# A change to a kernel

A Trainium2 kernel in Tile for eight cores. Each change is traced through the code before it is run; then its result is given, and at the end why.

## The reference

~~~python
import numpy as np
import jax
import jax.numpy as jnp
def _softmax(x, axis=-1):
    return jax.nn.softmax(x, axis=axis)
def _gelu(x):
    return jax.nn.gelu(x, approximate=True)
def _silu(x):
    return jax.nn.silu(x)
def _sigmoid(x):
    return jax.nn.sigmoid(x)
def _layernorm(x, axis=-1, eps=1e-05):
    m = jnp.mean(x, axis=axis, keepdims=True)
    v = jnp.var(x, axis=axis, keepdims=True)
    return (x - m) / jnp.sqrt(v + eps)
def _scatter_add(tgt, idx, src, axis=0):
    return tgt.at[idx].add(src)
def _segment_sum(src, seg, n):
    return jax.ops.segment_sum(src, seg, n)
kernel_name = 'mk_adj_ffn_d1_adj_r2_12a894'
def setup_float32(seed: int=0):
    np.random.seed(seed)
    _w = jnp.asarray
    def _rec_inputs():
        import jax
        import jax.numpy as jnp
        _gk = jax.random.key(0)
        x = -0.0005207 + 1.001 * jax.random.normal(jax.random.fold_in(_gk, 1), (4096, 128), jnp.float32)
        _a = jax.random.bernoulli(jax.random.fold_in(_gk, 2), 0.00195312, (4096, 4096))
        _af = _a.astype(jnp.float32)
        adj = _af
        return (x, adj)
    x, adj = _rec_inputs()
    def _L0_gnn_setup():
        import jax, jax.numpy as jnp
        import numpy as np
        N, M, D = (4096, 4096, 128)
        GAMMA = 0.1
        NEG = -9000000000000000.0
        XAVIER_GAIN = 1.414
        key = jax.random.key(0)
        k1, k2, k3, k4, k5 = jax.random.split(key, 5)
        input1 = jax.random.normal(k1, (N, D), dtype=jnp.float32)
        input2 = jax.random.normal(k2, (M, D), dtype=jnp.float32)
        adj = (jax.random.uniform(k3, (N, M)) < 0.004).astype(jnp.float32)
        std = XAVIER_GAIN * float(np.sqrt(2.0 / (D + 1)))
        a1 = jax.random.normal(k4, (D, 1), dtype=jnp.float32) * std
        a2 = jax.random.normal(k5, (D, 1), dtype=jnp.float32) * std
        return {'input1': input1, 'input2': input2, 'adj': adj, 'a1': a1, 'a2': a2}
    _L0_gnn_all = _L0_gnn_setup()
    _L0_gnn_in = {k: v for k, v in _L0_gnn_all.items() if k in ('input2', 'a1', 'a2')}
    del _L0_gnn_all
    def _L0_ffn_setup():
        import jax, jax.numpy as jnp
        import numpy as np
        IN_CH = 128
        OUT_CH = 128
        key = jax.random.key(0)
        kx, kw, kb = jax.random.split(key, 3)
        x = jax.random.normal(kx, (8, 2048, IN_CH), dtype=jnp.float32)
        bound = 1.0 / np.sqrt(IN_CH)
        weight = jax.random.uniform(kw, (OUT_CH, IN_CH), dtype=jnp.float32, minval=-bound, maxval=bound)
        bias = jax.random.uniform(kb, (OUT_CH,), dtype=jnp.float32, minval=-bound, maxval=bound)
        return {'x': x, 'weight': weight, 'bias': bias}
    _L0_ffn_all = _L0_ffn_setup()
    _L0_ffn_in = {k: v for k, v in _L0_ffn_all.items() if k in ('weight', 'bias')}
    del _L0_ffn_all
    return {'x': x, 'adj': adj, 'L0_gnn_input2': _L0_gnn_in['input2'], 'L0_gnn_a1': _L0_gnn_in['a1'], 'L0_gnn_a2': _L0_gnn_in['a2'], 'L0_ffn_weight': _L0_ffn_in['weight'], 'L0_ffn_bias': _L0_ffn_in['bias']}
def reference_float32(x, adj, L0_gnn_input2, L0_gnn_a1, L0_gnn_a2, L0_ffn_weight, L0_ffn_bias):
    import jax
    import jax.numpy as jnp
    def _L0_gnn_ref(input1, input2, adj, a1, a2):
        import jax, jax.numpy as jnp
        import numpy as np
        N, M, D = (4096, 4096, 128)
        GAMMA = 0.1
        NEG = -9000000000000000.0
        XAVIER_GAIN = 1.414
        e = input1 @ a1 + (input2 @ a2).T
        e = jnp.where(e > 0, e, 0.2 * e)
        att = jnp.where(adj > 0, e, NEG)
        att = jax.nn.softmax(att, axis=1)
        deg = jnp.sum(adj, axis=1, keepdims=True)
        att = att * deg
        att = GAMMA * att + (1.0 - GAMMA) * adj
        return att @ input2
    def _L0_ffn_ref(x, weight, bias):
        import jax, jax.numpy as jnp
        import numpy as np
        IN_CH = 128
        OUT_CH = 128
        return jnp.einsum('bsi,oi->bso', x, weight) + bias
    x = x + _L0_gnn_ref(_layernorm(x, axis=-1), L0_gnn_input2, adj, L0_gnn_a1, L0_gnn_a2)
    x = x + _L0_ffn_ref(_layernorm(x, axis=-1)[None], L0_ffn_weight, L0_ffn_bias)[0]
    return x
_drawn_inputs = setup_float32
def setup_float32(seed=0):
    import zlib
    import numpy as np
    out = dict(_drawn_inputs(seed))
    spreads = {}
    factors = {'L0_ffn_bias': 3.466}
    for name, (base, spread) in spreads.items():
        noise = np.random.default_rng([zlib.crc32(name.encode()), seed]).standard_normal(out[name].shape)
        drawn = base * np.exp(spread * noise) if base else spread * noise
        out[name] = jnp.asarray(drawn.astype(out[name].dtype))
    for name, factor in factors.items():
        out[name] = (out[name] * factor).astype(out[name].dtype)
    return out
def setup_inputs():
    return {k: jnp.asarray(v).astype(jnp.bfloat16) for k, v in setup_float32(0).items()}
def reference(**inputs):
    out = reference_float32(**{k: v.astype(jnp.float32) for k, v in inputs.items()})
    return jax.tree.map(lambda v: v.astype(jnp.bfloat16), out)
~~~

## The kernel

This version passes the check below.

~~~python
import math
import concourse.bass as bass
import concourse.tile as tile
from concourse import mybir
from concourse.masks import make_identity
BF = mybir.dt.bfloat16
F32 = mybir.dt.float32
I32 = mybir.dt.int32
ALU = mybir.AluOpType
ACT = mybir.ActivationFunctionType
AX = mybir.AxisListType
ET = mybir.EngineType
PSUM = bass.MemoryType.PSUM
N_IT = 4
N_JT = 32
LOG_SCALE = 72.0 * math.log(2.0)
LN_EPS = 1e-5
T_LIMIT = 20.0
RHO_LIMIT = 2.0 ** 25
NEG_BIG = -3.0e38
DEN_TINY = 2.0 ** -110
SETS = (range(0, 7), range(7, 12), range(12, 16), range(16, 21), range(21, 26), range(26, 32))
D1, P, D2, A, D3, E = SETS
N_EA, N_EP = 2, 1
CUT = 16
def input_shard_spec():
    return {
        "x": (("core_a", "core_b", "hbm"), None),
        "adj": (("core_a", "core_b", "hbm"), None),
    }
def kernel(tc, ins, outs):
    nc = tc.nc
    x, adj, vin = ins["x"], ins["adj"], ins["L0_gnn_input2"]
    a1, a2, wf, bias = ins["L0_gnn_a1"], ins["L0_gnn_a2"], ins["L0_ffn_weight"], ins["L0_ffn_bias"]
    out = outs[0]
    with (
        tc.tile_pool(name="const", bufs=1) as cp,
        tc.tile_pool(name="big", bufs=1) as bp,
        tc.tile_pool(name="work", bufs=2) as wp,
        tc.tile_pool(name="dram", bufs=1, space=bass.MemoryType.DRAM) as dp,
        tc.tile_pool(name="tp", bufs=2, space=PSUM) as tpp,
        tc.tile_pool(name="acc", bufs=1, space=PSUM) as accp,
        tc.tile_pool(name="misc", bufs=1, space=PSUM) as mp,
        tc.manual_schedule(engines={ET.PE, ET.DVE, ET.Activation, ET.SP, ET.Pool}),
    ):
        nc.scalar.preload_act_table_set("natural_log_exp_and_others")
        xs = cp.tile([128, N_IT, 128], BF, name="xs")
        nc.sync.dma_start(out=xs[:], in_=x[:, :].rearrange("(t p) d -> p t d", p=128))
        a1s = cp.tile([128, 1], BF, name="a1s")
        a2s = cp.tile([128, 1], BF, name="a2s")
        nc.scalar.dma_start(out=a1s[:], in_=a1[:, :])
        nc.scalar.dma_start(out=a2s[:], in_=a2[:, :])
        ws = cp.tile([128, 128], BF, name="ws")
        nc.scalar.dma_start(out=ws[:], in_=wf[:, :])
        bs = cp.tile([1, 128], BF, name="bs")
        nc.scalar.dma_start(out=bs[:], in_=bias[:].rearrange("(a d) -> a d", a=1))
        vT = [bp.tile([128, 1, 2048], BF, name=f"vT{h}") for h in range(2)]
        for h in range(2):
            nc.sync.dma_start_transpose(out=vT[h][:], in_=vin[h * 2048:(h + 1) * 2048, :])
        PIECES = {it: ((0, CUT), (CUT, N_JT)) for it in range(N_IT)}
        aTt = {}
        for it in range(N_IT):
            for lo, hi in PIECES[it]:
                aTt[it, lo] = bp.tile([128, hi - lo, 128], BF, name=f"aT{it}_{lo}")
                nc.sync.dma_start_transpose(out=aTt[it, lo][:], in_=adj[it * 128:(it + 1) * 128, lo * 128:hi * 128])
        def aT(it, lo, hi):
            for a, b in PIECES[it]:
                if a <= lo and hi <= b:
                    return aTt[it, a][:, lo - a:hi - a, :]
        warm = cp.tile([128, 128], BF, name="warm")
        nc.vector.memset(warm[:], -1.0)
        ones = cp.tile([128, 512], BF, name="ones")
        nc.vector.memset(ones[:], 1.0)
        nls = cp.tile([128, 1], F32, name="nls")
        nc.vector.memset(nls[:], -LOG_SCALE)
        epsc = cp.tile([128, 1], F32, name="epsc")
        nc.vector.memset(epsc[:], LN_EPS)
        tiny = cp.tile([128, 1], F32, name="tiny")
        nc.vector.memset(tiny[:], 1e-30)
        tinyd = cp.tile([128, 1], F32, name="tinyd")
        nc.vector.memset(tinyd[:], DEN_TINY * 2.0 ** 40)
        ident = cp.tile([128, 128], BF, name="ident")
        make_identity(nc, ident[:])
        identf = cp.tile([128, 128], F32, name="identf")
        make_identity(nc, identf[:])
        va = []
        for g in range(4):
            vg = bp.tile([128, 8, 130], BF, name=f"va{g}")
            nc.gpsimd.memset(vg[:, :, 128:130], 1.0)
            va.append(vg)
        wm = accp.tile([128, 512], F32, name="wm", tag="acc2")
        def spin(n):
            for _ in range(n):
                nc.tensor.matmul(wm[:, 0:128], lhsT=warm[:], rhs=warm[:], start=True, stop=True)
        spin(21)
        ea = cp.tile([128, N_JT], F32, name="ea")
        eb = cp.tile([128, N_JT], F32, name="eb")
        t_all = cp.tile([128, N_JT], F32, name="t_all")
        t2 = cp.tile([128, N_JT], F32, name="t2")
        tps = mp.tile([128, N_JT], F32, name="tps", tag="m")
        tvs, accs = {}, {}
        def v_cols(jt):
            return vT[jt // 16][:, 0, (jt % 16) * 128:(jt % 16) * 128 + 128]
        def v_dot(g):
            for jt in range(g * 8, g * 8 + 8):
                nc.tensor.matmul(tps[:, jt:jt + 1], lhsT=v_cols(jt), rhs=a2s[:],
                                 start=(jt == 0), stop=(jt % 8 == 7), skip_group_check=True)
        def v_back(g, bs=range(8)):
            if g not in tvs:
                tvs[g] = tpp.tile([128, 1024], BF, name="tv", tag="tp")
            for b in bs:
                nc.tensor.transpose(tvs[g][:, b * 128:(b + 1) * 128], v_cols(g * 8 + b), ident[:])
        def v_aug(g, eng=None):
            src = tvs[g][:].rearrange("p (b d) -> p b d", b=8)
            if eng is None:
                nc.scalar.activation(va[g][:, :, 0:128], src, ACT.Copy)
            else:
                eng.tensor_copy(out=va[g][:, :, 0:128], in_=src)
        def v_exp(lo, hi):
            hs = slice(lo, hi)
            nc.scalar.activation(ea[:, hs], tps[:, hs], ACT.Exp, bias=nls[:])
            nc.scalar.activation(eb[:, hs], tps[:, hs], ACT.Exp, bias=nls[:], scale=0.2)
        def product(it, jts, lhs, reg, first, last):
            if it not in accs:
                accs[it] = accp.tile([128, 512], F32, name=f"acc{it}", tag=f"acc{it}")
            for jt in jts:
                nc.tensor.matmul(accs[it][:, reg * 256:reg * 256 + 129], lhsT=lhs(jt),
                                 rhs=va[jt // 8][:, jt % 8, 0:129],
                                 start=(first and jt == 0), stop=(last and jt == N_JT - 1), skip_group_check=True)
        LO, HI = range(0, CUT), range(CUT, N_JT)
        def agg(it, jts=range(N_JT)):
            product(it, jts, lambda jt: aT(it, jt, jt + 1)[:, 0, :], 0, True, True)
        st = cp.tile([128, N_IT, 6], F32, name="st")
        mv = cp.tile([128, N_IT, 2], F32, name="mv")
        rs = cp.tile([128, N_IT], F32, name="rs")
        sc = cp.tile([128, 2, N_IT], F32, name="sc")
        sb = cp.tile([128, 2, N_IT], BF, name="sb")
        xT = cp.tile([128, 512], BF, name="xT")
        rho = cp.tile([128, 512], BF, name="rho")
        chk = cp.tile([128, 2], F32, name="chk")
        xmb = cp.tile([128, N_IT, 128], F32, name="xmb")
        x0 = cp.tile([128, N_IT, 128], F32, name="x0")
        us = [bp.tile([128, len(r), 512], BF, name=f"u{r[0]}") for r in SETS]
        def u(jt):
            for r, t in zip(SETS, us):
                if jt in r:
                    return t[:, jt - r[0], :]
        def upper(eng, jts):
            for jt in jts:
                eng.tensor_scalar(out=u(jt), in0=rho[:], scalar1=ea[:, jt:jt + 1], scalar2=eb[:, jt:jt + 1],
                                  op0=ALU.mult, op1=ALU.max)
        def upper_act(jts):
            lrs = [wp.tile([128, 512], F32, name="lr", bufs=4) for _ in jts]
            for jt, lr in zip(jts, lrs):
                nc.scalar.activation(lr[:], sp[:], ACT.Relu, bias=t_all[:, jt:jt + 1])
            for jt, lr in zip(jts, lrs):
                nc.scalar.activation(u(jt), lr[:], ACT.Exp, scale=0.8, bias=t2[:, jt:jt + 1])
        misc = accp.tile([128, 512], F32, name="misc", tag="acc3")
        bb = cp.tile([128, 128], F32, name="bb")
        wT = cp.tile([128, 128], BF, name="wT")
        tx = tpp.tile([128, 1024], BF, name="tx", tag="tp")
        for t in range(N_IT):
            nc.tensor.transpose(tx[:, t * 128:(t + 1) * 128], xs[:, t, :], ident[:])
        nc.tensor.matmul(misc[:, 260:261], lhsT=warm[:], rhs=a1s[:], start=True, stop=True)
        for t in range(N_IT):
            nc.vector.bn_stats(out=st[:, t, :], in_=xs[:, t, :])
        for t in range(N_IT):
            nc.vector.bn_aggr(out=mv[:, t, :], in_=st[:, t, :])
        nc.scalar.activation(xT[:], tx[:, 0:512], ACT.Copy)
        nc.scalar.activation(rs[:], mv[:, :, 1], ACT.Ln, bias=epsc[:])
        nc.scalar.activation(rs[:], rs[:], ACT.Exp, scale=-0.5)
        spin(7)
        for t in range(N_IT):
            nc.tensor.matmul(misc[:, 256 + t:257 + t], lhsT=xT[:, t * 128:(t + 1) * 128], rhs=a1s[:], start=True, stop=True)
        spin(6)
        wst = cp.tile([128, 1], F32, name="wst")
        wc = cp.tile([128, 128], BF, name="wc")
        nc.scalar.activation(wc[:], ws[:], ACT.Copy, scale=1.0 / 128.0, accum_out=wst[:])
        nc.gpsimd.tensor_scalar(out=wc[:], in0=ws[:], scalar1=wst[:], scalar2=None, op0=ALU.subtract)
        nc.vector.scalar_tensor_tensor(out=sc[:, 0, :], in0=mv[:, :, 0], scalar=misc[:, 260:261], in1=misc[:, 256:260],
                                       op0=ALU.mult, op1=ALU.add)
        nc.vector.tensor_tensor(out=sc[:, 1, :], in0=sc[:, 0, :], in1=rs[:], op=ALU.mult)
        nc.vector.tensor_tensor(out=sb[:, 0, :], in0=sc[:, 0, :], in1=rs[:], op=ALU.mult)
        nc.vector.tensor_tensor(out=sb[:, 1, :], in0=sc[:, 1, :], in1=sb[:, 0, :], op=ALU.subtract)
        def center(eng, its):
            for it in its:
                eng.tensor_scalar(out=x0[:, it, :], in0=xs[:, it, :], scalar1=mv[:, it, 0:1], scalar2=None,
                                  op0=ALU.subtract)
        def mean_bias(its):
            for it in its:
                nc.gpsimd.tensor_scalar(out=xmb[:, it, :], in0=bb[:], scalar1=mv[:, it, 0:1], scalar2=None,
                                        op0=ALU.add)
        v_dot(0)
        v_back(0)
        v_exp(0, 8)
        sp = mp.tile([128, 512], F32, name="sp", tag="sp")
        for h in range(2):
            for t in range(N_IT):
                nc.tensor.matmul(sp[:, t * 128:(t + 1) * 128], lhsT=sb[:, h, t:t + 1].broadcast_to([128, 128]),
                                 rhs=ident[:], start=(h == 0 and t == 0), stop=(h == 1), skip_group_check=True)
        v_dot(1)
        nc.tensor.matmul(misc[:, 128:256], lhsT=ones[0:1, 0:128], rhs=bs[:], start=True, stop=True)
        v_aug(0, nc.vector)
        center(nc.vector, range(0, 2))
        v_back(1)
        nc.scalar.activation(rho[:], sp[:], ACT.Exp, scale=0.8, accum_out=chk[:, 0:1])
        v_aug(1)
        v_dot(2)
        v_dot(3)
        v_back(2)
        okc = cp.tile([128, 2], BF, name="okc")
        flag = cp.tile([1, 1], I32, name="flag")
        upper(nc.vector, range(0, 2))
        nc.vector.tensor_reduce(out=chk[:, 1:2], in_=tps[:], axis=AX.X, op=ALU.max, apply_absolute_value=True)
        upper(nc.vector, range(2, 3))
        nc.vector.tensor_scalar(out=okc[:, 0:1], in0=chk[:, 1:2], scalar1=T_LIMIT, scalar2=None, op0=ALU.is_le)
        nc.vector.scalar_tensor_tensor(out=okc[:, 1:2], in0=chk[:, 0:1], scalar=RHO_LIMIT, in1=okc[:, 0:1],
                                       op0=ALU.is_le, op1=ALU.mult)
        v_exp(8, 32)
        nc.scalar.activation(t_all[:], tps[:], ACT.Copy)
        v_back(3)
        nc.tensor.matmul(misc[0:1, 0:1], lhsT=okc[:, 1:2], rhs=ones[:, 0:1], start=True, stop=True)
        upper(nc.gpsimd, P)
        upper(nc.gpsimd, E[N_EA:N_EA + N_EP])
        upper(nc.vector, range(3, 4))
        nc.vector.tensor_scalar(out=flag[:], in0=misc[0:1, 0:1], scalar1=127.5, scalar2=None, op0=ALU.is_lt)
        upper(nc.vector, D1[4:])
        nc.vector.tensor_scalar(out=t2[:], in0=t_all[:], scalar1=0.2, scalar2=-LOG_SCALE, op0=ALU.mult, op1=ALU.add)
        agg(0, LO)
        tw = tpp.tile([128, 1024], BF, name="tw", tag="tp")
        nc.tensor.transpose(tw[:, 0:128], wc[:], ident[:])
        v_aug(2)
        nc.scalar.activation(bb[:], misc[:, 128:256], ACT.Copy)
        v_aug(3)
        mean_bias(range(0, 2))
        upper_act(A[:2])
        upper_act(A[2:])
        nc.scalar.activation(wT[:], tw[:, 0:128], ACT.Copy)
        upper_act(E[:N_EA])
        unsafe = nc.values_load(flag[0:1, 0:1], engines=[ET.DVE, ET.SP, ET.Activation], min_val=0, max_val=1)
        with tc.If(unsafe > 0):
            t_dram = dp.tile([4096], F32, name="t_dram")
            m_dram = dp.tile([512], F32, name="m_dram")
            with tc.tile_pool(name="slow", bufs=1) as fp:
                nc.sync.dma_start(out=t_dram[:].rearrange("(c p) -> p c", p=128), in_=t_all[:])
                s_bc = fp.tile([128, 512], F32, name="s_bc")
                nc.scalar.activation(s_bc[:], sp[:], ACT.Copy)
                t_bc = fp.tile([128, 1024], F32, name="t_bc")
                rows = fp.tile([128, 1024], BF, name="rows")
                pen = fp.tile([128, 1024], F32, name="pen")
                mt = fp.tile([128, N_IT, 4], F32, name="mt")
                for g in range(4):
                    gs = slice(g * 1024, (g + 1) * 1024)
                    nc.sync.dma_start(out=t_bc[:], in_=t_dram[gs].rearrange("(a n) -> a n", a=1).broadcast_to([128, 1024]))
                    for it in range(N_IT):
                        nc.sync.dma_start(out=rows[:], in_=adj[it * 128:(it + 1) * 128, gs])
                        nc.vector.tensor_scalar(out=pen[:], in0=rows[:], scalar1=0.0, scalar2=NEG_BIG,
                                                op0=ALU.is_le, op1=ALU.mult)
                        nc.vector.tensor_tensor(out=pen[:], in0=pen[:], in1=t_bc[:], op=ALU.add)
                        nc.vector.tensor_reduce(out=mt[:, it, g:g + 1], in_=pen[:], axis=AX.X, op=ALU.max)
                mt2 = fp.tile([128, N_IT], F32, name="mt2")
                nc.vector.tensor_reduce(out=mt2[:], in_=mt[:], axis=AX.X, op=ALU.max)
                nc.sync.dma_start(out=m_dram[:].rearrange("(t p) -> p t", p=128), in_=mt2[:])
                m = fp.tile([128, 512], F32, name="m")
                nc.sync.dma_start(out=m[:], in_=m_dram[:].rearrange("(a n) -> a n", a=1).broadcast_to([128, 512]))
                nc.vector.tensor_tensor(out=m[:], in0=m[:], in1=s_bc[:], op=ALU.add)
                nc.vector.scalar_tensor_tensor(out=m[:], in0=m[:], scalar=0.2, in1=m[:], op0=ALU.mult, op1=ALU.max)
                for jt in range(N_JT):
                    z = fp.tile([128, 512], F32, name="z")
                    nc.vector.tensor_scalar(out=z[:], in0=s_bc[:], scalar1=t_all[:, jt:jt + 1], scalar2=None, op0=ALU.add)
                    nc.vector.scalar_tensor_tensor(out=z[:], in0=z[:], scalar=0.2, in1=z[:], op0=ALU.mult, op1=ALU.max)
                    nc.vector.tensor_tensor(out=z[:], in0=z[:], in1=m[:], op=ALU.subtract)
                    nc.vector.tensor_scalar(out=z[:], in0=z[:], scalar1=0.0, scalar2=-200.0, op0=ALU.min, op1=ALU.max)
                    nc.scalar.activation(z[:], z[:], ACT.Exp, bias=nls[:])
                    nc.vector.tensor_copy(out=u(jt), in_=z[:])
        ys, qs = {}, {}
        def epi_y(it):
            qs[it] = wp.tile([128, 2], F32, name="q", bufs=4)
            ys[it] = wp.tile([128, 128], F32, name="y", bufs=4)
            if it == N_IT - 1:
                nc.vector.scalar_tensor_tensor(out=ys[it][:], in0=accs[it][:, 0:128], scalar=0.9, in1=x0[:, it, :],
                                               op0=ALU.mult, op1=ALU.add)
            else:
                nc.scalar.activation(ys[it][:], accs[it][:, 0:128], ACT.Copy, scale=0.9)
            last = it == N_IT - 1
            if not last:
                epi_q(it)
        def epi_q(it):
            last = it == N_IT - 1
            nc.scalar.activation(qs[it][:, 0:1], accs[it][:, 128:129], ACT.Ln, scale=0.1 * (1.0 if last else 2.0 ** 40),
                                 bias=tiny[:])
            if last:
                nc.scalar.activation(qs[it][:, 0:1], qs[it][:, 0:1], ACT.Exp, scale=-1.0)
        def epi_yx(it):
            nc.gpsimd.tensor_tensor(out=ys[it][:], in0=ys[it][:], in1=x0[:, it, :], op=ALU.add)
        mine = bp.tile([128, N_IT, 128], BF, name="mine")
        every = bp.tile([128, N_IT, 1024], BF, name="every")
        w = [bp.tile([128, N_JT, 128], BF, name=f"w{it}") for it in range(N_IT)]
        def weights(it, lo, hi):
            for r, t in zip(SETS, us):
                if lo in r:
                    nc.vector.tensor_tensor(out=w[it][:, lo:hi, :], in0=aT(it, lo, hi),
                                            in1=t[:, lo - r[0]:hi - r[0], it * 128:(it + 1) * 128], op=ALU.min)
        def att(it, jts):
            product(it, jts, lambda jt: w[it][:, jt, :], 1, False, True)
        zs, rss, svs, zTs = {}, {}, {}, {}
        incs = []
        def epi_c(it):
            q, den = qs[it], accs[it][:, 384:385]
            if it < N_IT - 1:
                nc.scalar.activation(q[:, 1:2], den, ACT.Ln, bias=tinyd[:], scale=2.0 ** 40)
                nc.scalar.activation(q[:, 1:2], q[:, 1:2], ACT.Exp, scale=-1.0, bias=q[:, 0:1])
            else:
                nc.vector.tensor_scalar(out=q[:, 1:2], in0=den, scalar1=DEN_TINY, scalar2=q[:, 0:1],
                                        op0=ALU.max, op1=ALU.mult)
                nc.vector.reciprocal(out=q[:, 1:2], in_=q[:, 1:2])
        def epi_z(it):
            z = zs[it] = wp.tile([128, 128], F32, name="z", bufs=4)
            if it < 2:
                cn = wp.tile([128, 128], F32, name="cn")
                nc.scalar.activation(cn[:], accs[it][:, 256:384], ACT.Copy, scale=qs[it][:, 1:2])
                nc.gpsimd.tensor_tensor(out=z[:], in0=cn[:], in1=ys[it][:], op=ALU.add)
            else:
                nc.vector.scalar_tensor_tensor(out=z[:], in0=accs[it][:, 256:384], scalar=qs[it][:, 1:2],
                                               in1=ys[it][:], op0=ALU.mult, op1=ALU.add)
        def epi_x(it):
            nc.gpsimd.tensor_tensor(out=xmb[:, it, :], in0=zs[it][:], in1=xmb[:, it, :], op=ALU.add)
        def epi_bn(it):
            svs[it] = wp.tile([128, 8], F32, name="sv", bufs=4)
            nc.vector.bn_stats(out=svs[it][:, 0:6], in_=zs[it][:])
        def epi_ag(it):
            nc.vector.bn_aggr(out=svs[it][:, 6:8], in_=svs[it][:, 0:6])
        def epi_t(it):
            t = tpp.tile([128, 512], F32, name="zT", tag="tp")
            nc.tensor.transpose(t[:, 0:128], zs[it][:], identf[:])
            zTs[it] = wp.tile([128, 128], BF, name="zTs", bufs=4)
            if it < N_IT - 1:
                nc.scalar.activation(zTs[it][:], t[:, 0:128], ACT.Copy)
            else:
                nc.vector.tensor_copy(out=zTs[it][:], in_=t[:, 0:128])
        def epi_r(it):
            r = rss[it] = wp.tile([128, 1], F32, name="rr", bufs=4)
            nc.scalar.activation(r[:], svs[it][:, 7:8], ACT.Ln, bias=epsc[:])
            nc.scalar.activation(r[:], r[:], ACT.Exp, scale=-0.5)
        def epi_f(it):
            nc.tensor.matmul(accs[it][:, 0:128], lhsT=zTs[it][:], rhs=wT[:], start=True, stop=True)
        def wts(it, r):
            weights(it, r[0], r[-1] + 1)
        def step(it, r):
            wts(it, r)
            att(it, r)
        def upper_safe(r):
            with tc.If(unsafe == 0):
                upper(nc.vector, r)
        step(0, D1[:3])
        step(0, D1[3:])
        agg(0, HI)
        upper_safe(D2)
        step(0, D2)
        upper_safe(D3)
        agg(1, LO)
        step(1, D1)
        step(1, D2)
        step(0, D3)
        agg(1, HI)
        step(1, D3)
        step(0, A)
        step(1, A)
        agg(2, LO)
        step(0, P)
        step(1, P)
        epi_y(0)
        epi_yx(0)
        epi_y(1)
        epi_yx(1)
        center(nc.gpsimd, range(2, N_IT))
        upper_safe(E[N_EA + N_EP:])
        agg(2, HI)
        epi_y(2)
        epi_yx(2)
        step(0, E)
        epi_c(0)
        epi_z(0)
        epi_x(0)
        step(1, E)
        epi_c(1)
        epi_z(1)
        epi_x(1)
        step(2, D1)
        step(2, P)
        step(2, D2)
        step(2, A)
        agg(3, LO)
        step(2, D3)
        wts(2, E)
        wts(3, D1)
        wts(3, P)
        epi_bn(0)
        epi_ag(0)
        epi_bn(1)
        epi_ag(1)
        epi_r(0)
        epi_r(1)
        agg(3, HI)
        epi_t(0)
        epi_t(1)
        att(2, E)
        epi_f(0)
        epi_f(1)
        with tc.collective(replica_groups=[list(range(8))], shared_outs=[every[:]], sems=N_IT) as cc:
            def epi_o(it):
                if it == 2:
                    fr = wp.tile([128, 128], F32, name="fr")
                    nc.scalar.activation(fr[:], accs[it][:, 0:128], ACT.Copy, scale=rss[it][:])
                    nc.gpsimd.tensor_tensor(out=mine[:, it, :], in0=fr[:], in1=xmb[:, it, :], op=ALU.add)
                else:
                    nc.vector.scalar_tensor_tensor(out=mine[:, it, :], in0=accs[it][:, 0:128], scalar=rss[it][:],
                                                   in1=xmb[:, it, :], op0=ALU.mult, op1=ALU.add)
                incs.append(cc.remote_dma_broadcast_einops(every[:, it], mine[:, it], remote_sem=cc.sems[it],
                                                           repeat="R (a b) f -> S (R a) (b f)", sizes={"a": 16, "b": 8}))
            wts(3, D2)
            epi_y(3)
            wts(3, A)
            epi_o(0)
            epi_o(1)
            mean_bias(range(2, N_IT))
            epi_q(3)
            epi_c(2)
            att(3, D1)
            att(3, P)
            att(3, D2)
            att(3, A)
            step(3, D3)
            wts(3, E)
            epi_z(2)
            epi_x(2)
            epi_bn(2)
            epi_ag(2)
            epi_t(2)
            epi_r(2)
            att(3, E)
            epi_f(2)
            epi_o(2)
            epi_c(3)
            epi_z(3)
            epi_x(3)
            epi_bn(3)
            epi_ag(3)
            epi_r(3)
            epi_t(3)
            epi_f(3)
            epi_o(3)
            for it in range(N_IT):
                cc.wait_inc(cc.sems[it], incs[it], acquire=[every[:, it]])
                nc.sync.dma_start(out=out[:, :].rearrange("(r t a b) d -> t r a (b d)", r=8, a=16, b=8)[it],
                                  in_=every[:, it])
~~~

## The check

Each version is built for the chip and then run in the instruction-level simulator with its race detector on. The run must end, and the outputs must be finite and agree with the reference within bounds. A version can fail by a data race, a semaphore race, a deadlock, NaN or inf, wrong values, a read of memory that it has not written, or a refusal by the build. The simulator fills memory that was never written with NaN and refuses most reads of bytes that still belong to an earlier tile. Tile gives a tile its slot at its first write; tiles of one tag take their slots in the order in which the code first writes them, while other ready work may be reordered; a deadlock over slots is found when the kernel is built. The race detector takes semaphore waits and drains, with what follows from them, as order. Queue order serves between TensorE's matmuls and transposes, except in the row-tile case below; on another engine it does not order a compute instruction's write after an earlier compute instruction's read, whatever the distance. It also counts as data races, when nothing orders them, two engines on one PSUM bank and 32-partition quadrant, reads included; two matmuls from different row tiles of one tiling mode into one bank and quadrant; and two Pool instructions in which different Q7 cores both read or both write the same 16 partitions, the cores being counted from each operand's start partition. A wait on an engine's compute instruction covers its earlier compute instructions. Most reads of SBUF or PSUM bytes last written under another tensor's name are refused, padding included.

## Change 1, to the kernel above

~~~diff
--- before.py
+++ after.py
@@ -19,9 +19,9 @@
 RHO_LIMIT = 2.0 ** 25
 NEG_BIG = -3.0e38
 DEN_TINY = 2.0 ** -110
-SETS = (range(0, 7), range(7, 12), range(12, 16), range(16, 21), range(21, 26), range(26, 32))
-D1, P, D2, A, D3, E = SETS
-N_EA, N_EP = 2, 1
+SETS = (range(0, 7), range(7, 10), range(10, 14), range(14, 16), range(16, 20), range(20, 24), range(24, 32))
+D1, P1, A1, D2, P2, A2, D3 = SETS
+X_HI, X_LO = 1.109375, 1.0 / 0.9 - 1.109375
 CUT = 16
 def input_shard_spec():
     return {
@@ -59,8 +59,9 @@
             nc.sync.dma_start_transpose(out=vT[h][:], in_=vin[h * 2048:(h + 1) * 2048, :])
         PIECES = {it: ((0, CUT), (CUT, N_JT)) for it in range(N_IT)}
         aTt = {}
-        for it in range(N_IT):
-            for lo, hi in PIECES[it]:
+        for h in range(2):
+            for it in range(N_IT):
+                lo, hi = PIECES[it][h]
                 aTt[it, lo] = bp.tile([128, hi - lo, 128], BF, name=f"aT{it}_{lo}")
                 nc.sync.dma_start_transpose(out=aTt[it, lo][:], in_=adj[it * 128:(it + 1) * 128, lo * 128:hi * 128])
         def aT(it, lo, hi):
@@ -75,14 +76,19 @@
         nc.vector.memset(nls[:], -LOG_SCALE)
         epsc = cp.tile([128, 1], F32, name="epsc")
         nc.vector.memset(epsc[:], LN_EPS)
-        tiny = cp.tile([128, 1], F32, name="tiny")
-        nc.vector.memset(tiny[:], 1e-30)
+        epsz = cp.tile([128, 1], F32, name="epsz")
+        nc.vector.memset(epsz[:], LN_EPS / 0.81)
+        rb = cp.tile([128, 1], F32, name="rb")
+        nc.vector.memset(rb[:], 40.0 * math.log(2.0) - math.log(9.0))
         tinyd = cp.tile([128, 1], F32, name="tinyd")
         nc.vector.memset(tinyd[:], DEN_TINY * 2.0 ** 40)
         ident = cp.tile([128, 128], BF, name="ident")
         make_identity(nc, ident[:])
         identf = cp.tile([128, 128], F32, name="identf")
         make_identity(nc, identf[:])
+        idx = cp.tile([128, 2, 128], BF, name="idx")
+        nc.vector.tensor_scalar(out=idx[:, 0, :], in0=ident[:], scalar1=X_HI, scalar2=None, op0=ALU.mult)
+        nc.vector.tensor_scalar(out=idx[:, 1, :], in0=ident[:], scalar1=X_LO, scalar2=None, op0=ALU.mult)
         va = []
         for g in range(4):
             vg = bp.tile([128, 8, 130], BF, name=f"va{g}")
@@ -97,7 +103,7 @@
         eb = cp.tile([128, N_JT], F32, name="eb")
         t_all = cp.tile([128, N_JT], F32, name="t_all")
         t2 = cp.tile([128, N_JT], F32, name="t2")
-        tps = mp.tile([128, N_JT], F32, name="tps", tag="m")
+        tps = mp.tile([128, 512], F32, name="tps", tag="m")
         tvs, accs = {}, {}
         def v_cols(jt):
             return vT[jt // 16][:, 0, (jt % 16) * 128:(jt % 16) * 128 + 128]
@@ -120,16 +126,25 @@
             hs = slice(lo, hi)
             nc.scalar.activation(ea[:, hs], tps[:, hs], ACT.Exp, bias=nls[:])
             nc.scalar.activation(eb[:, hs], tps[:, hs], ACT.Exp, bias=nls[:], scale=0.2)
-        def product(it, jts, lhs, reg, first, last):
-            if it not in accs:
-                accs[it] = accp.tile([128, 512], F32, name=f"acc{it}", tag=f"acc{it}")
+        aggs, atts = {}, {}
+        def product(it, jts, lhs, dst, first, last):
             for jt in jts:
-                nc.tensor.matmul(accs[it][:, reg * 256:reg * 256 + 129], lhsT=lhs(jt),
-                                 rhs=va[jt // 8][:, jt % 8, 0:129],
+                nc.tensor.matmul(dst, lhsT=lhs(jt), rhs=va[jt // 8][:, jt % 8, 0:129],
                                  start=(first and jt == 0), stop=(last and jt == N_JT - 1), skip_group_check=True)
         LO, HI = range(0, CUT), range(CUT, N_JT)
-        def agg(it, jts=range(N_JT)):
-            product(it, jts, lambda jt: aT(it, jt, jt + 1)[:, 0, :], 0, True, True)
+        def agg(it, jts):
+            if it not in aggs:
+                t = accp.tile([128, 512], F32, name=f"acc{it}", tag=f"acc{it}")
+                aggs[it] = t[:, 0:129]
+                if it < N_IT - 1:
+                    atts[it] = t[:, 256:385]
+                else:
+                    atts[it] = mp.tile([128, 512], F32, name="att", tag="m")[:, 0:129]
+            product(it, jts, lambda jt: aT(it, jt, jt + 1)[:, 0, :], aggs[it], True, True)
+            if jts[0] == 0:
+                for h in range(2):
+                    nc.tensor.matmul(aggs[it][:, 0:128], lhsT=idx[:, h, :], rhs=xs[:, it, :], start=False, stop=False,
+                                     skip_group_check=True)
         st = cp.tile([128, N_IT, 6], F32, name="st")
         mv = cp.tile([128, N_IT, 2], F32, name="mv")
         rs = cp.tile([128, N_IT], F32, name="rs")
@@ -139,7 +154,6 @@
         rho = cp.tile([128, 512], BF, name="rho")
         chk = cp.tile([128, 2], F32, name="chk")
         xmb = cp.tile([128, N_IT, 128], F32, name="xmb")
-        x0 = cp.tile([128, N_IT, 128], F32, name="x0")
         us = [bp.tile([128, len(r), 512], BF, name=f"u{r[0]}") for r in SETS]
         def u(jt):
             for r, t in zip(SETS, us):
@@ -182,14 +196,6 @@
         nc.vector.tensor_tensor(out=sc[:, 1, :], in0=sc[:, 0, :], in1=rs[:], op=ALU.mult)
         nc.vector.tensor_tensor(out=sb[:, 0, :], in0=sc[:, 0, :], in1=rs[:], op=ALU.mult)
         nc.vector.tensor_tensor(out=sb[:, 1, :], in0=sc[:, 1, :], in1=sb[:, 0, :], op=ALU.subtract)
-        def center(eng, its):
-            for it in its:
-                eng.tensor_scalar(out=x0[:, it, :], in0=xs[:, it, :], scalar1=mv[:, it, 0:1], scalar2=None,
-                                  op0=ALU.subtract)
-        def mean_bias(its):
-            for it in its:
-                nc.gpsimd.tensor_scalar(out=xmb[:, it, :], in0=bb[:], scalar1=mv[:, it, 0:1], scalar2=None,
-                                        op0=ALU.add)
         v_dot(0)
         v_back(0)
         v_exp(0, 8)
@@ -201,42 +207,37 @@
         v_dot(1)
         nc.tensor.matmul(misc[:, 128:256], lhsT=ones[0:1, 0:128], rhs=bs[:], start=True, stop=True)
         v_aug(0, nc.vector)
-        center(nc.vector, range(0, 2))
         v_back(1)
         nc.scalar.activation(rho[:], sp[:], ACT.Exp, scale=0.8, accum_out=chk[:, 0:1])
         v_aug(1)
         v_dot(2)
         v_dot(3)
-        v_back(2)
         okc = cp.tile([128, 2], BF, name="okc")
         flag = cp.tile([1, 1], I32, name="flag")
         upper(nc.vector, range(0, 2))
-        nc.vector.tensor_reduce(out=chk[:, 1:2], in_=tps[:], axis=AX.X, op=ALU.max, apply_absolute_value=True)
+        nc.vector.tensor_reduce(out=chk[:, 1:2], in_=tps[:, 0:N_JT], axis=AX.X, op=ALU.max, apply_absolute_value=True)
         upper(nc.vector, range(2, 3))
         nc.vector.tensor_scalar(out=okc[:, 0:1], in0=chk[:, 1:2], scalar1=T_LIMIT, scalar2=None, op0=ALU.is_le)
         nc.vector.scalar_tensor_tensor(out=okc[:, 1:2], in0=chk[:, 0:1], scalar=RHO_LIMIT, in1=okc[:, 0:1],
                                        op0=ALU.is_le, op1=ALU.mult)
         v_exp(8, 32)
-        nc.scalar.activation(t_all[:], tps[:], ACT.Copy)
-        v_back(3)
+        nc.scalar.activation(t_all[:], tps[:, 0:N_JT], ACT.Copy)
         nc.tensor.matmul(misc[0:1, 0:1], lhsT=okc[:, 1:2], rhs=ones[:, 0:1], start=True, stop=True)
-        upper(nc.gpsimd, P)
-        upper(nc.gpsimd, E[N_EA:N_EA + N_EP])
+        upper(nc.gpsimd, P1)
+        upper(nc.gpsimd, P2)
         upper(nc.vector, range(3, 4))
         nc.vector.tensor_scalar(out=flag[:], in0=misc[0:1, 0:1], scalar1=127.5, scalar2=None, op0=ALU.is_lt)
+        nc.vector.tensor_scalar(out=t2[:], in0=t_all[:], scalar1=0.2, scalar2=-LOG_SCALE, op0=ALU.mult, op1=ALU.add)
         upper(nc.vector, D1[4:])
-        nc.vector.tensor_scalar(out=t2[:], in0=t_all[:], scalar1=0.2, scalar2=-LOG_SCALE, op0=ALU.mult, op1=ALU.add)
+        upper_act(A1[:2])
+        upper_act(A1[2:])
         agg(0, LO)
-        tw = tpp.tile([128, 1024], BF, name="tw", tag="tp")
-        nc.tensor.transpose(tw[:, 0:128], wc[:], ident[:])
+        v_back(2)
+        v_back(3)
         v_aug(2)
-        nc.scalar.activation(bb[:], misc[:, 128:256], ACT.Copy)
         v_aug(3)
-        mean_bias(range(0, 2))
-        upper_act(A[:2])
-        upper_act(A[2:])
-        nc.scalar.activation(wT[:], tw[:, 0:128], ACT.Copy)
-        upper_act(E[:N_EA])
+        upper_act(A2[:2])
+        upper_act(A2[2:])
         unsafe = nc.values_load(flag[0:1, 0:1], engines=[ET.DVE, ET.SP, ET.Activation], min_val=0, max_val=1)
         with tc.If(unsafe > 0):
             t_dram = dp.tile([4096], F32, name="t_dram")
@@ -273,58 +274,43 @@
                     nc.vector.tensor_scalar(out=z[:], in0=z[:], scalar1=0.0, scalar2=-200.0, op0=ALU.min, op1=ALU.max)
                     nc.scalar.activation(z[:], z[:], ACT.Exp, bias=nls[:])
                     nc.vector.tensor_copy(out=u(jt), in_=z[:])
-        ys, qs = {}, {}
-        def epi_y(it):
-            qs[it] = wp.tile([128, 2], F32, name="q", bufs=4)
-            ys[it] = wp.tile([128, 128], F32, name="y", bufs=4)
-            if it == N_IT - 1:
-                nc.vector.scalar_tensor_tensor(out=ys[it][:], in0=accs[it][:, 0:128], scalar=0.9, in1=x0[:, it, :],
-                                               op0=ALU.mult, op1=ALU.add)
-            else:
-                nc.scalar.activation(ys[it][:], accs[it][:, 0:128], ACT.Copy, scale=0.9)
-            last = it == N_IT - 1
-            if not last:
-                epi_q(it)
-        def epi_q(it):
-            last = it == N_IT - 1
-            nc.scalar.activation(qs[it][:, 0:1], accs[it][:, 128:129], ACT.Ln, scale=0.1 * (1.0 if last else 2.0 ** 40),
-                                 bias=tiny[:])
-            if last:
-                nc.scalar.activation(qs[it][:, 0:1], qs[it][:, 0:1], ACT.Exp, scale=-1.0)
-        def epi_yx(it):
-            nc.gpsimd.tensor_tensor(out=ys[it][:], in0=ys[it][:], in1=x0[:, it, :], op=ALU.add)
         mine = bp.tile([128, N_IT, 128], BF, name="mine")
         every = bp.tile([128, N_IT, 1024], BF, name="every")
         w = [bp.tile([128, N_JT, 128], BF, name=f"w{it}") for it in range(N_IT)]
-        def weights(it, lo, hi):
-            for r, t in zip(SETS, us):
-                if lo in r:
+        def wts(it, r):
+            lo, hi = r[0], r[-1] + 1
+            for rr, t in zip(SETS, us):
+                if lo in rr:
                     nc.vector.tensor_tensor(out=w[it][:, lo:hi, :], in0=aT(it, lo, hi),
-                                            in1=t[:, lo - r[0]:hi - r[0], it * 128:(it + 1) * 128], op=ALU.min)
+                                            in1=t[:, lo - rr[0]:hi - rr[0], it * 128:(it + 1) * 128], op=ALU.min)
         def att(it, jts):
-            product(it, jts, lambda jt: w[it][:, jt, :], 1, False, True)
-        zs, rss, svs, zTs = {}, {}, {}, {}
+            product(it, jts, lambda jt: w[it][:, jt, :], atts[it], True, True)
+        def step(it, r):
+            wts(it, r)
+            att(it, r)
+        def upper_safe(r):
+            with tc.If(unsafe == 0):
+                upper(nc.vector, r)
+        qs, nds, zs, rss, svs, zTs = {}, {}, {}, {}, {}, {}
         incs = []
         def epi_c(it):
-            q, den = qs[it], accs[it][:, 384:385]
+            q = qs[it] = wp.tile([128, 1], F32, name="q", bufs=4)
+            nds[it] = wp.tile([128, 128], F32, name="nd", bufs=4)
+            den = atts[it][:, 128:129]
             if it < N_IT - 1:
-                nc.scalar.activation(q[:, 1:2], den, ACT.Ln, bias=tinyd[:], scale=2.0 ** 40)
-                nc.scalar.activation(q[:, 1:2], q[:, 1:2], ACT.Exp, scale=-1.0, bias=q[:, 0:1])
+                nc.scalar.activation(q[:], den, ACT.Ln, bias=tinyd[:], scale=2.0 ** 40)
+                nc.scalar.activation(q[:], q[:], ACT.Exp, scale=-1.0, bias=rb[:])
             else:
-                nc.vector.tensor_scalar(out=q[:, 1:2], in0=den, scalar1=DEN_TINY, scalar2=q[:, 0:1],
-                                        op0=ALU.max, op1=ALU.mult)
-                nc.vector.reciprocal(out=q[:, 1:2], in_=q[:, 1:2])
+                nc.vector.tensor_scalar(out=q[:], in0=den, scalar1=DEN_TINY, scalar2=9.0, op0=ALU.max, op1=ALU.mult)
+                nc.vector.reciprocal(out=q[:], in_=q[:])
+            nc.scalar.activation(nds[it][:], atts[it][:, 0:128], ACT.Copy, scale=q[:])
         def epi_z(it):
             z = zs[it] = wp.tile([128, 128], F32, name="z", bufs=4)
-            if it < 2:
-                cn = wp.tile([128, 128], F32, name="cn")
-                nc.scalar.activation(cn[:], accs[it][:, 256:384], ACT.Copy, scale=qs[it][:, 1:2])
-                nc.gpsimd.tensor_tensor(out=z[:], in0=cn[:], in1=ys[it][:], op=ALU.add)
-            else:
-                nc.vector.scalar_tensor_tensor(out=z[:], in0=accs[it][:, 256:384], scalar=qs[it][:, 1:2],
-                                               in1=ys[it][:], op0=ALU.mult, op1=ALU.add)
+            nc.vector.scalar_tensor_tensor(out=z[:], in0=nds[it][:], scalar=aggs[it][:, 128:129],
+                                           in1=aggs[it][:, 0:128], op0=ALU.mult, op1=ALU.add)
         def epi_x(it):
-            nc.gpsimd.tensor_tensor(out=xmb[:, it, :], in0=zs[it][:], in1=xmb[:, it, :], op=ALU.add)
+            nc.scalar.activation(xmb[:, it, :], zs[it][:], ACT.Copy, scale=0.9)
+            nc.gpsimd.tensor_tensor(out=xmb[:, it, :], in0=bb[:], in1=xmb[:, it, :], op=ALU.add)
         def epi_bn(it):
             svs[it] = wp.tile([128, 8], F32, name="sv", bufs=4)
             nc.vector.bn_stats(out=svs[it][:, 0:6], in_=zs[it][:])
@@ -340,111 +326,101 @@
                 nc.vector.tensor_copy(out=zTs[it][:], in_=t[:, 0:128])
         def epi_r(it):
             r = rss[it] = wp.tile([128, 1], F32, name="rr", bufs=4)
-            nc.scalar.activation(r[:], svs[it][:, 7:8], ACT.Ln, bias=epsc[:])
+            nc.scalar.activation(r[:], svs[it][:, 7:8], ACT.Ln, bias=epsz[:])
             nc.scalar.activation(r[:], r[:], ACT.Exp, scale=-0.5)
         def epi_f(it):
-            nc.tensor.matmul(accs[it][:, 0:128], lhsT=zTs[it][:], rhs=wT[:], start=True, stop=True)
-        def wts(it, r):
-            weights(it, r[0], r[-1] + 1)
-        def step(it, r):
-            wts(it, r)
-            att(it, r)
-        def upper_safe(r):
-            with tc.If(unsafe == 0):
-                upper(nc.vector, r)
-        step(0, D1[:3])
-        step(0, D1[3:])
+            nc.tensor.matmul(aggs[it][:, 0:128], lhsT=zTs[it][:], rhs=wT[:], start=True, stop=True)
+        step(0, D1)
+        agg(1, LO)
+        upper_safe(D2)
+        step(1, D1)
+        step(0, D2)
+        step(1, D2)
+        upper_safe(D3[:3])
+        agg(2, LO)
+        step(2, D1)
+        step(0, A1)
+        step(0, P1)
+        step(1, A1)
+        step(1, P1)
+        tw = tpp.tile([128, 1024], BF, name="tw", tag="tp")
+        nc.tensor.transpose(tw[:, 0:128], wc[:], ident[:])
+        nc.scalar.activation(wT[:], tw[:, 0:128], ACT.Copy)
+        nc.scalar.activation(bb[:], misc[:, 128:256], ACT.Copy)
+        agg(3, LO)
+        step(2, A1)
+        step(2, P1)
+        step(2, D2)
+        step(3, D1)
+        step(3, A1)
+        step(3, P1)
+        step(3, D2)
+        upper_safe(D3[3:])
         agg(0, HI)
-        upper_safe(D2)
-        step(0, D2)
-        upper_safe(D3)
-        agg(1, LO)
-        step(1, D1)
-        step(1, D2)
+        step(0, P2)
         step(0, D3)
+        step(0, A2)
+        epi_c(0)
         agg(1, HI)
+        step(1, P2)
         step(1, D3)
-        step(0, A)
-        step(1, A)
-        agg(2, LO)
-        step(0, P)
-        step(1, P)
-        epi_y(0)
-        epi_yx(0)
-        epi_y(1)
-        epi_yx(1)
-        center(nc.gpsimd, range(2, N_IT))
-        upper_safe(E[N_EA + N_EP:])
-        agg(2, HI)
-        epi_y(2)
-        epi_yx(2)
-        step(0, E)
-        epi_c(0)
+        step(1, A2)
+        epi_c(1)
+        wts(2, P2)
+        wts(2, D3)
         epi_z(0)
         epi_x(0)
-        step(1, E)
-        epi_c(1)
-        epi_z(1)
-        epi_x(1)
-        step(2, D1)
-        step(2, P)
-        step(2, D2)
-        step(2, A)
-        agg(3, LO)
-        step(2, D3)
-        wts(2, E)
-        wts(3, D1)
-        wts(3, P)
         epi_bn(0)
+        wts(2, A2)
         epi_ag(0)
-        epi_bn(1)
-        epi_ag(1)
         epi_r(0)
-        epi_r(1)
-        agg(3, HI)
+        agg(2, HI)
+        att(2, P2)
         epi_t(0)
-        epi_t(1)
-        att(2, E)
+        att(2, D3)
         epi_f(0)
-        epi_f(1)
+        att(2, A2)
         with tc.collective(replica_groups=[list(range(8))], shared_outs=[every[:]], sems=N_IT) as cc:
             def epi_o(it):
                 if it == 2:
                     fr = wp.tile([128, 128], F32, name="fr")
-                    nc.scalar.activation(fr[:], accs[it][:, 0:128], ACT.Copy, scale=rss[it][:])
+                    nc.scalar.activation(fr[:], aggs[it][:, 0:128], ACT.Copy, scale=rss[it][:])
                     nc.gpsimd.tensor_tensor(out=mine[:, it, :], in0=fr[:], in1=xmb[:, it, :], op=ALU.add)
                 else:
-                    nc.vector.scalar_tensor_tensor(out=mine[:, it, :], in0=accs[it][:, 0:128], scalar=rss[it][:],
+                    nc.vector.scalar_tensor_tensor(out=mine[:, it, :], in0=aggs[it][:, 0:128], scalar=rss[it][:],
                                                    in1=xmb[:, it, :], op0=ALU.mult, op1=ALU.add)
                 incs.append(cc.remote_dma_broadcast_einops(every[:, it], mine[:, it], remote_sem=cc.sems[it],
                                                            repeat="R (a b) f -> S (R a) (b f)", sizes={"a": 16, "b": 8}))
-            wts(3, D2)
-            epi_y(3)
-            wts(3, A)
+            wts(3, P2)
+            wts(3, D3)
+            epi_z(1)
+            epi_x(1)
+            epi_bn(1)
+            wts(3, A2)
+            epi_ag(1)
+            epi_r(1)
+            epi_c(2)
             epi_o(0)
-            epi_o(1)
-            mean_bias(range(2, N_IT))
-            epi_q(3)
-            epi_c(2)
-            att(3, D1)
-            att(3, P)
-            att(3, D2)
-            att(3, A)
-            step(3, D3)
-            wts(3, E)
+            att(3, P2)
+            epi_t(1)
+            att(3, D3)
+            epi_f(1)
+            att(3, A2)
             epi_z(2)
             epi_x(2)
             epi_bn(2)
+            epi_o(1)
             epi_ag(2)
+            epi_r(2)
+            epi_c(3)
+            agg(3, HI[:8])
             epi_t(2)
-            epi_r(2)
-            att(3, E)
+            agg(3, HI[8:])
             epi_f(2)
-            epi_o(2)
-            epi_c(3)
             epi_z(3)
             epi_x(3)
             epi_bn(3)
+            epi_o(2)
             epi_ag(3)
             epi_r(3)
             epi_t(3)
~~~

### Trace

1. The hunks in order.
- `SETS` becomes D1 0-6, P1 7-9, A1 10-13, D2 14-15, P2 16-19, A2 20-23, D3 24-31, and `X_HI`, `X_LO` appear.
- The adjacency transposes are reordered, all low halves first.
- `tiny` goes; `epsz`, `rb`, `idx` ([128, 2, 128] BF) come.
- `tps` widens to [128, 512] under tag "m".
- `product` takes a destination. `agg` makes `acc{it}` and sets `aggs[it]` to columns 0:129. `atts[it]` is 256:385 of the same tile for it < 3, or a new "m" tile for it = 3. Two matmuls with `idx` add x.
- `x0`, `center`, `mean_bias` go.
- The prologue moves `v_back(2)`, `v_back(3)`, `tw`, `bb`, `wT`, `t2` and the `upper_act` calls.
- `epi_y`, `epi_q`, `epi_yx` go; `epi_c`, `epi_z`, `epi_x`, `epi_r` change; `att` passes `first=True`.
- The main schedule is rewritten.

2. Do the new sets cover 0..31 and respect the pieces? Lower sets end at 15 and upper ones start at 16, so `aT(it, lo, hi)` always finds its piece, with CUT = 16. `u` for D1 is written in slices 0-1, 2, 3, 4-6 on DVE. P1 and P2 come from Pool, A1 and A2 from ACT in pairs, D2 and `D3[:3]`, `D3[3:]` from `upper_safe`. Every `u(jt)` has a writer before its `wts`: `upper_safe(D3[3:])` precedes `step(0, D3)`.

3. PSUM space: two "tp" banks, acc0..acc3, "m" and "sp" make 8 banks of 2 KiB. `tps` at 512 fp32 is exactly one bank, where padding already put it. The count holds.

4. Can the tag reuse deadlock or read foreign data?
- acc3 holds `misc`, last read by `nc.scalar.activation(bb[:], misc[:, 128:256], ACT.Copy)`, which stands before `agg(3, LO)`.
- acc2 holds `wm`, which only the spins use.
- "m" passes from `tps` to `att` at the first matmul of `step(3, D1)`. The last `tps` readers are the reduce, `v_exp(8, 32)` and the `t_all` copy, all far earlier, and the slow branch uses `t_all` and `sp`.
- "tp" runs tx, tv0, tv1, tv2, tv3, tw, zT. tv2 needs tv0 free (`v_aug(0, nc.vector)`), and tv3 needs tv1 free (`v_aug(1)`); both precede. `agg(0, LO)` needs only va0 and va1.

No cycle appears.

5. Are the new names written before reading? `idx` comes from `ident` on DVE. `rb` and `epsz` are memsets. `t2` is now written before `upper_act(A1[:2])` and reads `t_all`, which ACT wrote earlier. `bb` and `wT` are filled before `epi_x` and `epi_f`. The reduce reads only `tps[:, 0:N_JT]`, all of it written by the four `v_dot` calls. `xmb` is now written by the ACT copy in `epi_x` before the Pool add reads it.

6. Operand legality: `epi_z` reads `nds` in SBUF, one tensor from PSUM and a pointer scalar from PSUM. The Trainium skill's page on PSUM allows one tensor input from PSUM on VectorE and does not count pointer scalars. Pool gets `bb`, `xmb`, `fr`, all SBUF. The `idx` matmul has K = 128, output 128 columns, bf16 inputs. These are legal.

7. Is the intended algebra right? X_HI + X_LO = 1/0.9, and 1.109375 = 71/64 fits bf16. The intended z is agg + x/0.9 + att·deg/(9·den), and 0.9·z is the old residual plus aggregation. For it < 3, exp(-ln(2^40·den) + 40 ln 2 - ln 9) = 1/(9·den). The normalisation of a z scaled by 1/0.9 uses eps/0.81, and the mean is removed by the row-centred `wc`. The algebra is sound provided the accumulators hold full sums.

8. Do the accumulators hold full sums? The old `att` passed `1, False, True`, so only `agg`'s jt = 0 had start in the shared bank. The new line is `product(it, jts, lambda jt: w[it][:, jt, :], atts[it], True, True)` with `start=(first and jt == 0)`. So `att(it, D1)` issues a start matmul at jt = 0. For it = 3 the destination is its own "m" bank and needs that. For it = 0, 1, 2 it is `t[:, 256:385]` of the bank that holds `aggs[it] = t[:, 0:129]`.

9. The bits for it = 0 in acc0, in TensorE program order:
- `agg(0, LO)`: jt = 0 with start clears the bank, writes columns 0:129 and sets their bits. jt 1..15 add. The two `idx` matmuls add x/0.9 into 0:128.
- `step(0, D1)`: jt = 0 has start. The Trainium skill's page on PSUM says a first matmul clears the bits of the whole 2 KiB bank on the quadrants written, not only of its own columns. M = 128, so all four quadrants lose the bits of columns 0:129; the data stays. Bits 256:385 are then set, and jt 1..6 add.
- D2, A1, P1 add into 256:385.
- `agg(0, HI)`: jt = 16 has start=False and finds bits 0:129 clear, so it overwrites. jt 17..31 add to that.

The sum over jt 0..15, the x/0.9 term and the low half of the degree in column 128 are lost. The attention sum survives, since the `agg` HI matmuls carry no start.

10. Could order rescue it? The matmuls run in program order on one engine. For it = 1, `agg(1, LO)` precedes `step(1, D1)`, with `agg(1, HI)` much later. For it = 2, `agg(2, LO)` precedes `step(2, D1)`, then `agg(2, HI)`. All three lose the low half. Tile 3 is intact: `agg(3, LO)` and `agg(3, HI)` stand alone in acc3.

11. Size: the density 0.00195 over 4096 columns gives about 8 neighbours per row, so about 4 vanish, together with the residual x itself, of unit spread. 384 of each core's 512 rows are off by order one, which no bf16 bound would cover. Everything stays finite: a zero remaining degree only zeroes a product, and the variance takes `epsz`.

12. Does anything come earlier? `skip_group_check=True` turns off the group check on these matmuls. The DVE and ACT readers of `aggs` and `atts` follow TensorE writes to the same tiles, so Tile orders them by bank. In the collective block `epi_o(0)`, `epi_o(1)`, `epi_o(2)`, `epi_o(3)` still append in order, so `incs[it]` matches `cc.sems[it]`. No race, hang or unwritten read shows.

13. Weighing: the start matmul of `att` in the shared bank is met on every schedule and raises no error by itself. The forecast is finite but wrong outputs for three of the four row tiles.

Verdict before the run: it gives wrong values (chance of passing: 3 in 100).

### Result

The version gave wrong values.

~~~text
AssertionError: relative error 6.218627e-01 > 2e-2
assert 0.6218627103342584 < 0.02
~~~

## Trying a fix

Steps 8 to 10 found this: the start matmul of `att` at jt = 0 costs row tiles 0 to 2 their low-half sums, hence relative error 6.218627e-01 against the bound 2e-2. Only tile 3, with its own `att` bank, needs that start.

~~~diff
--- before.py
+++ after.py
@@ -285,5 +285,5 @@
                                             in1=t[:, lo - rr[0]:hi - rr[0], it * 128:(it + 1) * 128], op=ALU.min)
         def att(it, jts):
-            product(it, jts, lambda jt: w[it][:, jt, :], atts[it], True, True)
+            product(it, jts, lambda jt: w[it][:, jt, :], atts[it], it == N_IT - 1, True)
         def step(it, r):
             wts(it, r)
~~~

For tiles 0 to 2, `agg(it, LO)` clears the whole bank before `step(it, D1)`, so the first attention matmul overwrites columns 256:385 and keeps the bits of 0:129. Tile 3 still starts its own bank at jt = 0. No tile, slot or order changes. A2 follows the stop at jt = 31, which has no effect on the bits. The remaining risk is a hidden rounding error or race; the scale algebra holds, so a pass is likely. Chance of passing: 91 in 100.

The patched version passed the check.

The pass confirms that `first` in `att` was the fault. It also shows that the new sets, the "m" and "tp" reuse and the x/0.9 algebra hold in the simulator; the patched version was not run on a chip. The patch cures the fault and adds no wait. It gives up only the start for tiles 0 to 2.

## Why change 1 failed

The deciding rule is from the Trainium skill's page on PSUM: a start matmul clears the written-bits of its whole 2 KiB bank on the quadrants it writes and leaves the data. A later matmul without a start overwrites wherever it finds the bit clear.

Before the change, `att` passed `False` as `first`. The start of `agg` at jt = 0 had already cleared the attention columns, so the first attention matmul overwrote old data there without a start of its own.

A chip would be harmed too: the page reports this clearing and overwriting as measured on trn2, with no error raised (this kernel there: not run).

The trace in hindsight. Step 9 decided it, and it holds.

Step 8 is false in "only `agg`'s jt = 0 had start in the shared bank": the old `epi_f` also wrote `accs[it][:, 0:128]` with `start=True`. It came after both sums had been read, so it did no harm.

Step 10's "stand alone in acc3" has the same gap: `misc` uses that bank before, and `epi_f(3)` writes it afterwards. Tile 3 still keeps its full sum.

The count of 384 of 512 rows holds.

To carry over. When a change gives a second accumulation group its own start flag, check for each tile whether its columns share a 2 KiB bank and quadrants with a group that already holds a partial sum and still has matmuls without start to come.
